# Vector engine's per-round setup in the scatter by source moved into the end of the preceding round, with the last round peeled

A Trainium2 kernel in raw Bass, reviewed for correctness before it was run.

## The reference

~~~python
import numpy as np
import jax
import jax.numpy as jnp
def _softmax(x, axis=-1):
    return jax.nn.softmax(x, axis=axis)
def _gelu(x):
    return jax.nn.gelu(x, approximate=True)
def _silu(x):
    return jax.nn.silu(x)
def _sigmoid(x):
    return jax.nn.sigmoid(x)
def _layernorm(x, axis=-1, eps=1e-05):
    m = jnp.mean(x, axis=axis, keepdims=True)
    v = jnp.var(x, axis=axis, keepdims=True)
    return (x - m) / jnp.sqrt(v + eps)
def _scatter_add(tgt, idx, src, axis=0):
    return tgt.at[idx].add(src)
def _segment_sum(src, seg, n):
    return jax.ops.segment_sum(src, seg, n)
kernel_name = 'mk_gnn_preln_d4_gnn_r8_81ebe8'
def setup_inputs(seed: int=0):
    np.random.seed(seed)
    _w = jnp.asarray
    def _rec_inputs():
        import jax
        import jax.numpy as jnp
        _gk = jax.random.key(seed)
        x = -0.000202 + 1 * jax.random.normal(jax.random.fold_in(_gk, 1), (12500, 64), jnp.float32)
        _s = jax.random.randint(jax.random.fold_in(_gk, 2), (100000,), 0, 12500, jnp.int32)
        _d = jax.random.randint(jax.random.fold_in(_gk, 3), (100000,), 0, 12500, jnp.int32)
        _loop = jnp.arange(12500, dtype=jnp.int32)
        src = jnp.concatenate([_s, _d, _loop])
        dst = jnp.concatenate([_d, _s, _loop])
        _o = jnp.argsort(dst, stable=True)
        src = src[_o]
        dst = dst[_o]
        edge_attr_64 = -5.16925e-05 + 1.00005 * jax.random.normal(jax.random.fold_in(_gk, 13), (212500, 64), jnp.float32)
        edge_weight = jax.random.uniform(jax.random.fold_in(_gk, 15), (212500,), jnp.float32, 0.0, 1)
        return (x, src, dst, edge_attr_64, edge_weight)
    x, src, dst, edge_attr_64, edge_weight = _rec_inputs()
    def _L0_gnn_setup():
        import jax, jax.numpy as jnp
        import numpy as np
        N = 12500
        E = 200000
        IN_F = 64
        OUT_F = 64
        BN_EPS = 1e-05
        def _t_o_inv_perm(n):
            idx = np.arange(n)
            p = idx * 4 % n + idx * 4 // n
            inv = np.empty(n, dtype=np.int64)
            inv[p] = idx
            return (p, inv)
        def make_hamilton(weight):
            r, i, j, k = jnp.split(weight, 4, axis=1)
            hamilton = jnp.concatenate([jnp.concatenate([r, -i, -j, -k], axis=1), jnp.concatenate([i, r, -k, j], axis=1), jnp.concatenate([j, k, r, -i], axis=1), jnp.concatenate([k, -j, i, r], axis=1)], axis=0)
            return hamilton
        key = jax.random.key(seed)
        ks = jax.random.split(key, 5)
        x = jax.random.normal(ks[0], (N, IN_F), dtype=jnp.float32)
        edge_row = jax.random.randint(ks[1], (E,), 0, N, dtype=jnp.int64)
        edge_col = jax.random.randint(ks[2], (E,), 0, N, dtype=jnp.int64)
        edge_val = jax.random.uniform(ks[3], (E,), dtype=jnp.float32)
        stdv = np.sqrt(6.0 / (IN_F // 4 + OUT_F))
        weight = jax.random.uniform(ks[4], (IN_F // 4, OUT_F), minval=-stdv, maxval=stdv, dtype=jnp.float32)
        gamma = jnp.ones((OUT_F,), dtype=jnp.float32)
        beta = jnp.zeros((OUT_F,), dtype=jnp.float32)
        return {'x': x, 'edge_row': edge_row, 'edge_col': edge_col, 'edge_val': edge_val, 'weight': weight, 'gamma': gamma, 'beta': beta}
    _L0_gnn_all = _L0_gnn_setup()
    _L0_gnn_in = {k: v for k, v in _L0_gnn_all.items() if k in ('weight', 'gamma', 'beta')}
    del _L0_gnn_all
    def _L1_gnn_setup():
        import jax, jax.numpy as jnp
        import numpy as np
        N_NODES = 12500
        N_EDGES = 156250
        D_IN = 64
        D_OUT = 64
        key = jax.random.key(seed)
        k1, k2, k3, k4 = jax.random.split(key, 4)
        features = jax.random.normal(k1, (N_NODES, D_IN), dtype=jnp.float32)
        limit = float(np.sqrt(6.0 / (D_IN + D_OUT)))
        weight = jax.random.uniform(k2, (D_IN, D_OUT), minval=-limit, maxval=limit, dtype=jnp.float32)
        bias = jnp.zeros((D_OUT,), dtype=jnp.float32)
        src = jax.random.randint(k3, (N_EDGES,), 0, N_NODES, dtype=jnp.int32)
        dst = jax.random.randint(k4, (N_EDGES,), 0, N_NODES, dtype=jnp.int32)
        return {'features': features, 'weight': weight, 'bias': bias, 'src': src, 'dst': dst, 'n_nodes': N_NODES}
    _L1_gnn_all = _L1_gnn_setup()
    _L1_gnn_in = {k: v for k, v in _L1_gnn_all.items() if k in ('weight', 'bias')}
    del _L1_gnn_all
    def _L2_gnn_setup():
        import jax, jax.numpy as jnp
        import numpy as np
        N_NODES = 12500
        N_EDGES = 200000
        D = 64
        key = jax.random.key(seed)
        ks = jax.random.split(key, 7)
        x = jax.random.normal(ks[0], (N_NODES, D), dtype=jnp.float32)
        edge_index = jax.random.randint(ks[1], (2, N_EDGES), 0, N_NODES, dtype=jnp.int64)
        edge_attr = jax.random.normal(ks[2], (N_EDGES, D), dtype=jnp.float32)
        s = 1.0 / np.sqrt(D)
        W1 = jax.random.normal(ks[3], (D, D), dtype=jnp.float32) * s
        b1 = jnp.zeros((D,), dtype=jnp.float32)
        W2 = jax.random.normal(ks[4], (D, D), dtype=jnp.float32) * s
        b2 = jnp.zeros((D,), dtype=jnp.float32)
        return {'x': x, 'edge_index': edge_index, 'edge_attr': edge_attr, 'W1': W1, 'b1': b1, 'W2': W2, 'b2': b2}
    _L2_gnn_all = _L2_gnn_setup()
    _L2_gnn_in = {k: v for k, v in _L2_gnn_all.items() if k in ('W1', 'b1', 'W2', 'b2')}
    del _L2_gnn_all
    def _L3_gnn_setup():
        import jax, jax.numpy as jnp
        import numpy as np
        EPS = 1e-05
        def _bn(h, g, b):
            m = h.mean(axis=0)
            v = ((h - m) ** 2).mean(axis=0)
            return (h - m) * jax.lax.rsqrt(v + EPS) * g + b
        key = jax.random.key(seed)
        ks = jax.random.split(key, 12)
        N, E, G = (6250, 100000, 16)
        Dn = De = Du = Dout = 64
        x = jax.random.normal(ks[0], (N, Dn), jnp.float32)
        edge_index = jax.random.randint(ks[1], (2, E), 0, N, jnp.int64)
        edge_attr = jax.random.normal(ks[2], (E, De), jnp.float32)
        u = jax.random.normal(ks[3], (G, Du), jnp.float32)
        batch = jnp.sort(jax.random.randint(ks[4], (N,), 0, G, jnp.int64))
        s = lambda k, i, o: jax.random.normal(k, (i, o), jnp.float32) * (1.0 / np.sqrt(i))
        return {'x': x, 'edge_index': edge_index, 'edge_attr': edge_attr, 'u': u, 'batch': batch, 'W1a': s(ks[5], Dn + De, Dout), 'g1a': jnp.ones((Dout,)), 'b1a': jnp.zeros((Dout,)), 'W1b': s(ks[6], Dout, Dout), 'g1b': jnp.ones((Dout,)), 'b1b': jnp.zeros((Dout,)), 'W2a': s(ks[7], Dn + Dout + Du, Dout), 'g2a': jnp.ones((Dout,)), 'b2a': jnp.zeros((Dout,)), 'W2b': s(ks[8], Dout, Dout), 'g2b': jnp.ones((Dout,)), 'b2b': jnp.zeros((Dout,))}
    _L3_gnn_all = _L3_gnn_setup()
    _L3_gnn_in = {k: v for k, v in _L3_gnn_all.items() if k in ('u', 'W1a', 'g1a', 'b1a', 'W1b', 'g1b', 'b1b', 'W2a', 'g2a', 'b2a', 'W2b', 'g2b', 'b2b')}
    del _L3_gnn_all
    return {'x': x, 'src': src, 'dst': dst, 'edge_attr_64': edge_attr_64, 'edge_weight': edge_weight, 'L0_gnn_weight': _L0_gnn_in['weight'], 'L0_gnn_gamma': _L0_gnn_in['gamma'], 'L0_gnn_beta': _L0_gnn_in['beta'], 'L1_gnn_weight': _L1_gnn_in['weight'], 'L1_gnn_bias': _L1_gnn_in['bias'], 'L2_gnn_W1': _L2_gnn_in['W1'], 'L2_gnn_b1': _L2_gnn_in['b1'], 'L2_gnn_W2': _L2_gnn_in['W2'], 'L2_gnn_b2': _L2_gnn_in['b2'], 'L3_gnn_u': _L3_gnn_in['u'], 'L3_gnn_W1a': _L3_gnn_in['W1a'], 'L3_gnn_g1a': _L3_gnn_in['g1a'], 'L3_gnn_b1a': _L3_gnn_in['b1a'], 'L3_gnn_W1b': _L3_gnn_in['W1b'], 'L3_gnn_g1b': _L3_gnn_in['g1b'], 'L3_gnn_b1b': _L3_gnn_in['b1b'], 'L3_gnn_W2a': _L3_gnn_in['W2a'], 'L3_gnn_g2a': _L3_gnn_in['g2a'], 'L3_gnn_b2a': _L3_gnn_in['b2a'], 'L3_gnn_W2b': _L3_gnn_in['W2b'], 'L3_gnn_g2b': _L3_gnn_in['g2b'], 'L3_gnn_b2b': _L3_gnn_in['b2b']}
def reference(x, src, dst, edge_attr_64, edge_weight, L0_gnn_weight, L0_gnn_gamma, L0_gnn_beta, L1_gnn_weight, L1_gnn_bias, L2_gnn_W1, L2_gnn_b1, L2_gnn_W2, L2_gnn_b2, L3_gnn_u, L3_gnn_W1a, L3_gnn_g1a, L3_gnn_b1a, L3_gnn_W1b, L3_gnn_g1b, L3_gnn_b1b, L3_gnn_W2a, L3_gnn_g2a, L3_gnn_b2a, L3_gnn_W2b, L3_gnn_g2b, L3_gnn_b2b):
    import jax
    import jax.numpy as jnp
    def _L0_gnn_ref(x, edge_row, edge_col, edge_val, weight, gamma, beta):
        import jax, jax.numpy as jnp
        import numpy as np
        N = 12500
        E = 200000
        IN_F = 64
        OUT_F = 64
        BN_EPS = 1e-05
        def _t_o_inv_perm(n):
            idx = np.arange(n)
            p = idx * 4 % n + idx * 4 // n
            inv = np.empty(n, dtype=np.int64)
            inv[p] = idx
            return (p, inv)
        def make_hamilton(weight):
            r, i, j, k = jnp.split(weight, 4, axis=1)
            hamilton = jnp.concatenate([jnp.concatenate([r, -i, -j, -k], axis=1), jnp.concatenate([i, r, -k, j], axis=1), jnp.concatenate([j, k, r, -i], axis=1), jnp.concatenate([k, -j, i, r], axis=1)], axis=0)
            return hamilton
        n_in = x.shape[1]
        n_out = weight.shape[1]
        hamilton = make_hamilton(weight)
        _, inv_in = _t_o_inv_perm(n_in)
        _, inv_out = _t_o_inv_perm(n_out)
        hamilton = hamilton[inv_in][:, inv_out]
        support = x @ hamilton
        msg = edge_val[:, None] * support[edge_col]
        out = jax.ops.segment_sum(msg, edge_row, num_segments=x.shape[0])
        mean = jnp.mean(out, axis=0)
        var = jnp.mean((out - mean) ** 2, axis=0)
        y = gamma * (out - mean) * jax.lax.rsqrt(var + BN_EPS) + beta
        return jnp.tanh(y)
    def _L1_gnn_ref(features, weight, bias, src, dst, n_nodes):
        import jax, jax.numpy as jnp
        import numpy as np
        N_NODES = 12500
        N_EDGES = 156250
        D_IN = 64
        D_OUT = 64
        ones_e = jnp.ones(src.shape[0], dtype=features.dtype)
        deg_out = jnp.maximum(jax.ops.segment_sum(ones_e, src, num_segments=n_nodes), 1.0)
        deg_in = jnp.maximum(jax.ops.segment_sum(ones_e, dst, num_segments=n_nodes), 1.0)
        h = features * (deg_out ** (-0.5))[:, None] @ weight
        rst = jax.ops.segment_sum(h[src], dst, num_segments=n_nodes)
        rst = rst * (deg_in ** (-0.5))[:, None] + bias
        return rst
    def _L2_gnn_ref(x, edge_index, edge_attr, W1, b1, W2, b2):
        import jax, jax.numpy as jnp
        import numpy as np
        N_NODES = 12500
        N_EDGES = 200000
        D = 64
        src = edge_index[0]
        dst = edge_index[1]
        msg = jax.nn.relu(x[src] + edge_attr)
        agg = jax.ops.segment_sum(msg, dst, num_segments=x.shape[0])
        h = x + agg
        h = jax.nn.relu(h @ W1 + b1)
        return h @ W2 + b2
    def _L3_gnn_ref(x, edge_index, edge_attr, u, batch, W1a, g1a, b1a, W1b, g1b, b1b, W2a, g2a, b2a, W2b, g2b, b2b):
        import jax, jax.numpy as jnp
        import numpy as np
        EPS = 1e-05
        def _bn(h, g, b):
            m = h.mean(axis=0)
            v = ((h - m) ** 2).mean(axis=0)
            return (h - m) * jax.lax.rsqrt(v + EPS) * g + b
        N = x.shape[0]
        row, col = (edge_index[0], edge_index[1])
        h = jnp.concatenate([x[col], edge_attr], axis=1)
        h = jax.nn.relu(_bn(h @ W1a, g1a, b1a))
        h = _bn(h @ W1b, g1b, b1b)
        seg = jax.ops.segment_sum(h, row, num_segments=N)
        cnt = jax.ops.segment_sum(jnp.ones((h.shape[0],), h.dtype), row, num_segments=N)
        agg = seg / jnp.maximum(cnt, 1.0)[:, None]
        h2 = jnp.concatenate([x, agg, u[batch]], axis=1)
        h2 = jax.nn.relu(_bn(h2 @ W2a, g2a, b2a))
        return _bn(h2 @ W2b, g2b, b2b)
    edge_index = jnp.stack([src, dst])
    batch0 = jnp.zeros((12500,), jnp.int32)
    h = jnp.maximum(_layernorm(x, axis=-1), 0.0)
    x = x + _L0_gnn_ref(h, src, dst, edge_weight, L0_gnn_weight, L0_gnn_gamma, L0_gnn_beta)
    h = jnp.maximum(_layernorm(x, axis=-1), 0.0)
    x = x + _L1_gnn_ref(h, L1_gnn_weight, L1_gnn_bias, src, dst, 12500)
    h = jnp.maximum(_layernorm(x, axis=-1), 0.0)
    x = x + _L2_gnn_ref(h, edge_index, edge_attr_64, L2_gnn_W1, L2_gnn_b1, L2_gnn_W2, L2_gnn_b2)
    h = jnp.maximum(_layernorm(x, axis=-1), 0.0)
    x = x + _L3_gnn_ref(h, edge_index, edge_attr_64, L3_gnn_u, batch0, L3_gnn_W1a, L3_gnn_g1a, L3_gnn_b1a, L3_gnn_W1b, L3_gnn_g1b, L3_gnn_b1b, L3_gnn_W2a, L3_gnn_g2a, L3_gnn_b2a, L3_gnn_W2b, L3_gnn_g2b, L3_gnn_b2b)
    return x
_drawn_inputs = setup_inputs
def setup_inputs(seed=0):
    import zlib
    import numpy as np
    out = dict(_drawn_inputs(seed))
    spreads = {'L0_gnn_gamma': (1.0, 0.6),
     'L0_gnn_beta': (0.0, 0.1),
     'L1_gnn_bias': (0.0, 0.1),
     'L2_gnn_b1': (0.0, 0.8),
     'L2_gnn_b2': (0.0, 0.718),
     'L3_gnn_g1a': (1.0, 0.6),
     'L3_gnn_b1a': (0.0, 0.8),
     'L3_gnn_g1b': (1.0, 0.6),
     'L3_gnn_b1b': (0.0, 0.8),
     'L3_gnn_g2a': (1.0, 0.6),
     'L3_gnn_b2a': (0.0, 0.8),
     'L3_gnn_g2b': (1.0, 0.6),
     'L3_gnn_b2b': (0.0, 0.753)}
    factors = {'L3_gnn_u': 8.0}
    for name, (base, spread) in spreads.items():
        noise = np.random.default_rng([zlib.crc32(name.encode()), seed]).standard_normal(out[name].shape)
        drawn = base * np.exp(spread * noise) if base else spread * noise
        out[name] = jnp.asarray(drawn.astype(out[name].dtype))
    for name, factor in factors.items():
        out[name] = (out[name] * factor).astype(out[name].dtype)
    return out
~~~

## The kernel before

This version passed the check below.

Parts that the change does not touch are left out, as marked.

~~~python
from contextlib import ExitStack
import concourse.bass as bass
from concourse import mybir
F32 = mybir.dt.float32
BF16 = mybir.dt.bfloat16
I32 = mybir.dt.int32
I16 = mybir.dt.int16
ALU = mybir.AluOpType
ACT = mybir.ActivationFunctionType
AX = mybir.AxisListType.X
ENG = mybir.EngineType
P = 128
N = 12500
E = 212500
D = 64
NB = -(-N // P)
NP = NB * P
LAST = N - (NB - 1) * P
NT = -(-E // P)
VALID = E - (NT - 1) * P
CH = 16
RING = 128
CHUNKS = RING // CH
UNIT = RING
TP = -(-NT // UNIT) * UNIT
ROUNDS = TP // UNIT
PAD = NP
LAG = 96
KS = TP + LAG
assert NT + NB - 1 <= KS
KC = -(-KS // P)
TS = 1760
GRAN = 4
assert TS * P >= E + (GRAN - 1) * NB + NB * (P - 1) and TS % 160 == 0
TRASH = TS * P
TSS = TS + -(-(TP * P - E) // P)
KT = -(-TS // P)
LEAST = -(-E // P)
GROUPS_D = 576
assert GROUPS_D * P * GRAN >= E + (GRAN - 1) * NB * NB + GRAN * NB * (P - 1)
TD = GROUPS_D * GRAN
TSX = -(-TS // P) * P
BLANK_ROW = TS * P
AIMED = 660
KD = -(-AIMED // P)
PARTS = 3 * D
# ... lines 47 to 50 left out
BODY_D = 24
BODIES_D = GROUPS_D // GRAN // BODY_D
GRAM_TILES = 12
TARGET_BANKS = 4
DEEP3 = 4
GRAM_TP = GROUPS_D // GRAN * GRAM_TILES
ROWS_N = GRAM_TP * P
assert ROWS_N >= E + (GRAN - 1) * NB + 2 * GRAN * P
ROWA = D + 1
BODY = 160
BODIES = TS // BODY
CB = 8
DEEP = 5
NOWHERE = NP - 1
LOW = 1e30
TAIL = 32
LOADS = 48
SLACK = 32
EARLY = SLACK - 4
PAIRS_EARLY = 56
BANK_COUNT = 8
BANK = 512
SPARE = NB + 2
BUCKETS = NB + 1
RW = D + 1
REC_LANE, REC_DST, REC_HID, REC_ATTR = RW, RW + 1, RW + 2, RW + 2 + D
REC = REC_ATTR + D
FIRST = RW + 2
SB = 16
Q = NB // 2
GP = 7
GROUPS = Q // GP
EPS = 1e-5
ACT_BUCKETS = 60
SHRUNK = 1 - 2.0 ** -17
BOTH = 2 * SPARE * RW
EXT = 3644
NODE = NB * RW
ARENA = 31104
SCRATCH = 4 * P + 2 * P + 4 * SPARE + 8
WEIGHTS = ("hamilton", "l1", "l2a", "l2b", "l3_h", "l3_b", "l3_x", "l3_agg", "l3_out")
VECTORS = ("gamma", "beta", "l2_b1", "l2_b2", "l3_u", "g2a", "b2a", "g2b", "b2b", "scale", "shift")
ROWS = ("l1_bias", "g1a", "b1a", "g1b", "b1b")
class Memory:
    pass
SERIAL = []
def new_semaphore(nc, name):
    SERIAL.append(name)
    return nc.alloc_semaphore(name=f"{name}_{len(SERIAL)}")
def sems(nc, *names):
    return {n: new_semaphore(nc, n) for n in names}
def ring(nc, name, n):
    return [new_semaphore(nc, f"{name}{i}_") for i in range(n)]
def node_rows(ap, lo, hi):
    return ap[lo * P:hi * P, :].rearrange("(b p) f -> p b f", p=P)
def allocate(nc, ctx):
    def sb(name, shape, dt=F32):
        return ctx.enter_context(nc.sbuf_tensor(name, shape, dt))
    def dram(name, shape, dt=F32):
        return nc.dram_tensor(name, shape, dt).ap()
# ... lines 111 to 251 left out
    m.banks = ctx.enter_context(nc.psum_tensor("banks", [P, 8 * 512], F32))
# ... lines 253 to 303 left out
def plan_edges(nc, m, a):
    with ExitStack() as ctx:
# ... lines 306 to 308 left out
        sb = lambda name, shape, dt=F32: ctx.enter_context(nc.sbuf_tensor(name, shape, dt))
# ... lines 310 to 327 left out
        sums = flat[:, TP:2 * TP].bitcast(I32)
        narrow = flat[:, 2 * TP:3 * TP].bitcast(BF16)[:, 0:TP]
        junk16 = flat[:, 2 * TP:3 * TP].bitcast(BF16)[:, TP:2 * TP]
        flat_i = m.work[:, 0:KC * P].bitcast(I32)
# ... lines 332 to 336 left out
        def _(sp):
# ... lines 338 to 343 left out
            sp.wait_ge(s["blank"], 5)
            sp.dma_start(sorted_tiles[:, LEAST:TS, :], m.blank_record[:, 0:REC].unsqueeze(1).to_broadcast([P, TS - LEAST, REC])
                         ).then_inc(s["filled"], 16)
            sp.dma_start(m.x[:, 0:NB - 1, :], node_rows(a["x"], 0, NB - 1)).then_inc(s["x_in"], 16)
# ... lines 348 to 385 left out
        def _(dve):
# ... lines 387 to 399 left out
            v.tensor_scalar(lane_i, src_i, P - 1, None, ALU.bitwise_and).then_inc(s["lane"], 1)
            v.tensor_scalar(sums, src_i, 7, None, ALU.arith_shift_right).then_inc(s["narrow"], 1)
            dve.wait_ge(s["narrow"], 1)
            v.tensor_copy(m.bucket[:, :], sums).then_inc(s["narrow"], 1)
            v.tensor_copy(narrow, sums).then_inc(s["narrow"], 1)
            v.tensor_scalar(bias[:, :], m.block_base[:, 0:BUCKETS], -1.0 / P, 0.5, ALU.mult, ALU.add).then_inc(s["narrow"], 1)
            dve.wait_ge(s["narrow"], 4)
            v.sem_inc(s["bias"], 1)
            dve.wait_ge(s["ends_in"], 16)
# ... lines 409 to 434 left out
            for b in range(1, first_act):
                dve.wait_ge(s["less"], b + 1)
                v.tensor_scalar(junk16, narrow, float(b), 0.0, ALU.is_lt, ALU.add,
                                accum_out=less[:, b:b + 1]).then_inc(s["less"], 1)
            dve.wait_ge(s["less"], first_act + 1)
# ... lines 440 to 485 left out
FILLED_EARLY = 24
def fill_blanks(nc, engine, kind, m, lo, hi):
    pairs = m.sorted.rearrange("(p t) f -> p (t f)", p=P)
    for b in range(lo, hi):
        if b % 8 == 0:
            last = run_values(nc, kind, m.last_tile[0:1, b:min(b + 8, hi)], TS - 1)
        engine.dma_start(pairs[:, bass.ds(last[b % 8] * REC, 2 * REC)], m.blank_record[:, :]).then_inc(m.filled, 16)
def layer_norm(nc, m, degrees=None, table=None, copy=None, fills=0):
    with ExitStack() as ctx:
# ... lines 495 to 498 left out
        halves = (slice(0, NB // 2), slice(NB // 2, NB))
        wide = lambda t: t.unsqueeze(2).to_broadcast([P, NB // 2, D])
        over, root = m.small[:, 0:NB], m.small[:, NB:2 * NB]
        block = ctx.enter_context(nc.Block())
        @block.vector
        def _(dve):
            v = nc.vector
            if degrees is not None:
                v.tensor_scalar(over, degrees[:, :], 1.0, None, ALU.max).then_inc(s["degree"], 1)
            for n, part in enumerate(halves):
# ... lines 509 to 512 left out
                v.tensor_tensor(centred[:, part, :], m.x[:, part, :], wide(m.stat[:, part]), ALU.add).then_inc(s["centred"], 1)
            if degrees is not None:
                dve.wait_ge(s["degree"], 2)
                v.reciprocal(over, root).then_inc(s["degree"], 1)
# ... lines 517 to 521 left out
            for n, part in enumerate(halves):
                dve.wait_ge(s["rooted"], n + 1)
                v.reciprocal(m.stat2[:, part], m.stat[:, part]).then_inc(s["variance"], 1)
                dve.wait_ge(s["variance"], 5 + n)
                if degrees is not None:
                    dve.wait_ge(s["degree"], 3 + n)
                    v.tensor_tensor(m.stat2[:, part], m.stat2[:, part], over[:, part], ALU.mult).then_inc(s["degree"], 1)
# ... lines 529 to 532 left out
        def _(act):
            if degrees is not None:
                act.wait_ge(s["degree"], 1)
                nc.scalar.activation(root, over, ACT.Sqrt).then_inc(s["degree"], 1)
# ... lines 537 to 539 left out
            for n, part in enumerate(halves):
                act.wait_ge(s["variance"], 2 * n + 2)
                nc.scalar.activation(m.stat[:, part], m.stat2[:, part], ACT.Sqrt).then_inc(s["rooted"], 1)
            if copy is not None:
                for n, part in enumerate(halves):
                    act.wait_ge(s["normed"], n + 1)
                    nc.scalar.activation(copy[:, part, :], to[:, part, :], ACT.Copy)
        if fills:
            @block.sync
            def _(sp):
                fill_blanks(nc, sp, ENG.SP, m, 0, fills)
        if table is not None:
            @block.sync
            def _(sp):
# ... lines 554 to 557 left out
BANKS = ((0, 4), (4, GP))
# ... lines 559 to 567 left out
def in_pairs(engine, units, body, lead=None):
    pairs = units // 2 if lead is None else (units - 1) // 2
    if lead is not None:
        lead(0, 0)
    with engine.Fori(0, pairs) as i:
        for n in range(2):
            if lead is not None:
                lead(i, n + 1)
            body(i, n)
    for u in range(2 * pairs, units):
        if lead is not None and u + 1 < units:
            lead(u // 2, u % 2 + 1)
        body(u // 2, u % 2)
# ... lines 581 to 585 left out
def node_product(nc, m, sources, weight, put, rows=None, low_beyond=False):
    with ExitStack() as ctx:
# ... lines 588 to 599 left out
        def _(pe):
            def turn(i, n):
# ... lines 602 to 604 left out
                for b, (lo, hi) in enumerate(BANKS):
                    for q in range(lo, hi):
                        last = nc.tensor.transpose(m.psum[n % 2 * 2 + b][:, (q - lo) * P:(q - lo + 1) * P],
                                                   m.together[n % 2][:, q * P:(q + 1) * P], m.ident[:, :])
                    last.then_inc(s["turned"], 1)
            def multiply(i, n):
                g = 2 * i + n
                pe.wait_ge(s["put"], two_before(g))
                for b, (lo, hi) in enumerate(BANKS):
                    pe.wait_ge(s["columns"], after(g, b + 1))
                    for q in range(lo, hi):
                        to = m.psum[4 + n * 2 + b][:, (q - lo) * P:(q - lo + 1) * P]
                        last = nc.tensor.matmul(to, m.turned[n][:, q * P:(q + 1) * P], weight[:, :], start=True, stop=True)
                    last.then_inc(s["product"], 1)
            pe.sem_inc(s["columns"], 4)
            pe.sem_inc(s["put"], 4)
# ... lines 621 to 633 left out
        def _(dve):
# ... lines 635 to 644 left out
            if low_beyond:
                dve.wait_ge(s["low"], 1)
                dve.wait_ge(s["put"], after(GROUPS - 1, 2))
                last = rows[:, (NB - 1) * D:NB * D]
                nc.vector.tensor_scalar(last, last, low, None, ALU.add).then_inc(s["low"], 1)
        if rows is not None:
            @block.sync
            def _(sp):
                table = m.table.rearrange("(b p) f -> p b f", p=P)
                size = 2 * GP
                def store(at, ready):
                    sp.wait_ge(s["put"], ready)
                    settle(sp)
                    sp.dma_start(table[:, bass.ds(at, size), :], rows[:, bass.ds(at * D, size * D)].rearrange("p (b f) -> p b f", f=D)
                                 ).then_inc(s["kept"], 16)
                with sp.Fori(0, GROUPS - 1) as g:
                    store(g * size, after(g, 2))
                if low_beyond:
# ... lines 663 to 667 left out
def row_over(m, b):
    lo, hi = BANKS[b]
    return m.shift_row[:, 0:D].unsqueeze(1).to_broadcast([P, 2 * (hi - lo), D])
def put_shifted_rows(nc, m, to):
    return lambda dve, partial, g, b, rows: nc.vector.tensor_tensor(group_of(to, g, *BANKS[b]), rows, row_over(m, b), ALU.add)
def put_shifted_rows_with_edges(nc, m, to):
    def put(dve, partial, g, b, rows):
        lo, hi = BANKS[b]
        has_edge = m.din[:, bass.ds(g * (2 * GP) + 2 * lo, 2 * (hi - lo))].unsqueeze(2).to_broadcast([P, 2 * (hi - lo), D])
        part = group_of(to, g, lo, hi)
        nc.vector.tensor_tensor(part, rows, row_over(m, b), ALU.add).then_inc(partial, 1)
# ... lines 679 to 691 left out
def scatter_by_source(nc, m, a):
    with ExitStack() as ctx:
# ... lines 694 to 698 left out
        scattered = ring(nc, "scattered", 2 * CH)
        s |= sems(nc, "rows_stored", "rows_back", "blocks_in", "blocks_known", "narrow")
        blocks_in, first_lane = m.scale_row[:, 0:RING].bitcast(I32), m.shift_row[:, 0:RING]
        numbers4, bucket16 = m.numbers4, m.bucket16
        block = ctx.enter_context(nc.Block())
        out = m.out_ring.rearrange("p (s f) -> p s f", f=REC)
# ... lines 705 to 708 left out
        QUAD = 4
        quads = RING // QUAD
        bank_of = lambda n: 5 + n % 2
        @block.sync
        def _(sp):
# ... lines 714 to 724 left out
            def both(i, c, more=True):
                if more and c == 1:
                    sp.wait_ge(s["blocks_known"], i + 2)
                    settle(sp)
# ... lines 729 to 731 left out
                rows(i + 1, c)
                sp.wait_ge(s["hid"], i * quads + (c + 1) * (CH // QUAD))
                settle(sp)
                attr(i, c + 2)
                h = c % 2
                for done in scattered[h * CH:(h + 1) * CH]:
                    sp.wait_ge(done, i * (16 * CHUNKS // 2) + (c + 2) // 2 * 16)
                settle(sp)
                sp.dma_start(out[:, h * CH:(h + 1) * CH, REC_ATTR:REC],
                             attr_tiles[:, bass.ds(i * RING + (c + 2) * CH, CH), :]).then_inc(rec_attr[h], 16)
            blocks(-1, RING - LAG)
            for c in range(CHUNKS):
                rows(0, c)
            sp.wait_ge(s["blocks_known"], 1)
            blocks(0)
            for c in range(2):
                attr(0, c)
                sp.dma_start(out[:, c * CH:(c + 1) * CH, REC_ATTR:REC], attr_tiles[:, c * CH:(c + 1) * CH, :]).then_inc(rec_attr[c], 16)
            for r in range(2):
                sp.dma_start(m.plan_rows[3 + r, 0:KT * P].rearrange("(c p) -> p c", p=P), m.sorted_i[:, r, :],
                             allow_slow_non_contiguous=True).then_inc(s["rows_stored"], 16)
            sp.wait_ge(s["rows_stored"], 32)
            for r, to in enumerate((m.sorted_block, m.sorted_bank[0:1, :])):
                sp.dma_start(to[:, 0:KT * P], m.plan_rows[3 + r, 0:KT * P].rearrange("(a k) -> a k", a=1)).then_inc(s["rows_back"], 16)
            with sp.Fori(0, ROUNDS - 1) as i:
                for c in range(CHUNKS):
                    both(i, c)
            for c in range(CHUNKS - 2):
                both(ROUNDS - 1, c, False)
            for c in range(CHUNKS):
                sp.wait_ge(rows_in[c], 16 * (ROUNDS + (1 if c < CHUNKS - 2 else 0)))
            sp.wait_ge(s["rows_back"], 32)
        @block.vector
        def _(dve):
            v = nc.vector
            v.memset(m.z_ring, 0.0).then_inc(s["blank"], 1)
            v.memset(out[:, :, D:RW], 1.0).then_inc(s["blank"], 1)
            v.memset(m.support[:, NB * D:SPARE * D], 0.0).then_inc(s["blank"], 1)
            dve.wait_ge(s["opened"], 1)
            v.tensor_copy(rank, m.counters[:, :]).then_inc(s["blank"], 1)
            v.tensor_copy(numbers4, m.iota_row[:, 0:BUCKETS].unsqueeze(2).to_broadcast([P, BUCKETS, QUAD])).then_inc(s["blank"], 1)
            v.memset(m.marks.rearrange("p q f s -> p (q f s)"), 0.0).then_inc(s["blank"], 1)
            dve.wait_ge(s["blank"], 6)
            v.sem_inc(s["cleared"], quads)
            v.sem_inc(s["placed"], 1)
            v.sem_inc(s["idx"], 2)
            v.sem_inc(s["onehot"], EARLY)
            v.sem_inc(s["z_added"], SLACK)
            def beats(i, first, ranks):
                slots = {}
                def know(first=0):
                    dve.wait_ge(s["blocks_in"], i * 16 + 32)
                    v.tensor_scalar(first_lane[:, first:RING], blocks_in[:, first:RING], float(P), m.lane_no[:, :], ALU.mult, ALU.add
                                    ).then_inc(s["blocks_known"], 1)
                    dve.wait_ge(s["blocks_known"], i + 2)
                def narrow():
                    v.tensor_copy(bucket16, m.bucket[:, bass.ds(i * RING, RING)]).then_inc(s["narrow"], 1)
                    dve.wait_ge(s["narrow"], i + 1)
                def mark(q):
                    v.tensor_tensor(m.marks[:, q % 2, 0:BUCKETS, :], numbers4,
                                    bucket16[:, q * QUAD:(q + 1) * QUAD].unsqueeze(1).to_broadcast([P, BUCKETS, QUAD]),
                                    ALU.is_equal).then_inc(s["marked"], 1)
                def place(j):
                    n = i * RING + j
                    dve.wait_ge(s["ranked"], n + 1)
                    if j % CH == 0:
                        dve.wait_ge(s["idx"], i * CHUNKS + j // CH + 1)
                    v.scalar_tensor_tensor(m.junk[:, j % 2, 0:BUCKETS], m.iota_row[:, 0:BUCKETS], m.bucket[:, bass.ds(n, 1)],
                                           rank, ALU.is_equal, ALU.mult,
                                           accum_out=m.place[:, j % (2 * CH):j % (2 * CH) + 1]).then_inc(s["placed"], 1)
                def aim(c):
                    h, to = c % 2 * CH, c % 4 * CH
                    turn = i * (3 * CHUNKS) + 3 * c
                    whole, lane, tile = (p[:, :] for p in m.place_i)
                    dve.wait_ge(s["placed"], i * RING + (c + 1) * CH + 1)
                    v.tensor_copy(whole, m.place[:, h:h + CH]).then_inc(s["moved"], 1)
                    dve.wait_ge(s["moved"], turn + 1)
                    v.tensor_scalar(lane, whole, P - 1, None, ALU.bitwise_and).then_inc(s["moved"], 1)
                    v.tensor_scalar(tile, whole, 7, None, ALU.arith_shift_right).then_inc(s["moved"], 1)
                    dve.wait_ge(s["row"], i * quads + c * (CH // QUAD) + PAIRS_EARLY)
                    dve.wait_ge(s["moved"], turn + 3)
                    v.scalar_tensor_tensor(m.idx[:, to:to + CH], lane, float(TSS), tile, ALU.mult, ALU.add).then_inc(s["idx"], 1)
                def match(j):
                    k = i * RING + LAG + j
                    if (LAG + j) % 8 == 0:
                        slots.update(enumerate(group(nc, ENG.DVE, m.plan, 2, k, RING - 1), j))
                    if (LAG + j) % CH == 0:
                        c = (LAG + j) // CH
                        dve.wait_ge(rows_in[c % CHUNKS], i * 16 + c // CHUNKS * 16 + 16)
                    dve.wait_ge(s["z"], ahead(k - 4, SLACK))
                    v.tensor_scalar(m.onehot[:, j % 4, :], m.row_ring[:, bass.ds(slots[j] * P, P)],
                                    first_lane[:, j:j + 1], None, ALU.is_equal).then_inc(s["onehot"], 1)
                def add(j):
                    k = i * RING + LAG + j
                    dve.wait_ge(s["z"], ahead(k, SLACK))
                    dve.wait_ge(s["z_added"], k + SLACK)
                    dve.wait_ge(s["cleared"], i * quads + (LAG + 2 + j + QUAD - 1) // QUAD)
                    z = m.z_ring[:, bass.ds(slots[j] * D, D)]
                    v.tensor_tensor(z, z, m.psum[j % 4][:, 0:D], ALU.add).then_inc(s["z_added"], 1)
                know(first)
                if ranks:
                    narrow()
                    mark(0)
                for j in range(first, RING + 2):
                    if ranks and j % QUAD == 1 and j // QUAD + 1 < quads:
                        mark(j // QUAD + 1)
                    if j < RING:
                        match(j)
                    if j >= first + 2:
                        add(j - 2)
                    if ranks and j < RING:
                        place(j)
                        if j % CH == CH - 1:
                            aim(j // CH)
            beats(-1, RING - LAG, False)
            with dve.Fori(0, ROUNDS) as i:
                beats(i, 0, True)
            v.sem_inc(s["z_added"], 1)
        @block.tensor
        def _(pe):
            pe.sem_inc(s["z"], SLACK)
            for to in (upto_block, rank):
                opened = nc.tensor.matmul(to, m.upto16[:, :], zero16[:, 0:BUCKETS], start=True, stop=False, skip_group_check=True)
            opened.then_inc(s["opened"], 1)
            pe.wait_ge(s["blank"], 6)
            def marks_of(j):
                return m.marks[:, j // QUAD % 2, 0:BUCKETS, j % QUAD]
            def count(i, j):
                n = i * RING + j
                if j % QUAD == 0:
                    pe.wait_ge(s["marked"], i * quads + j // QUAD + 1)
                pe.wait_ge(s["placed"], n + 1)
                nc.tensor.matmul(rank, m.from16[:, :], marks_of(j - 1), start=False, stop=False,
                                 skip_group_check=True)
                nc.tensor.matmul(rank, m.upto16[:, :], marks_of(j), start=False, stop=False,
                                 skip_group_check=True).then_inc(s["ranked"], 1)
                if j % QUAD == 0:
                    pe.wait_ge(s["below"], n + QUAD)
                nc.tensor.matmul(upto_block[0:BUCKETS, :], marks_of(j), m.below[:, j % 8, 0:BUCKETS], start=False, stop=False,
                                 skip_group_check=True).then_inc(s["held"], 1)
            def beats(i, first, with_pairs):
                blocks = {}
                for j in range(first, RING):
                    k = i * RING + LAG + j
                    if (LAG + j) % 8 == 0:
                        blocks.update(enumerate(group(nc, ENG.PE, m.plan, 0, k, SPARE - 1), j))
                    if with_pairs:
                        count(i, j)
                    pe.wait_ge(s["onehot"], ahead(k, EARLY))
                    pe.wait_ge(s["z_added"], ahead(k - 4, SLACK))
                    nc.tensor.matmul(m.psum[j % 4][:, 0:D], m.onehot[:, j % 4, :], m.support[:, bass.ds(blocks[j] * D, D)],
                                     start=True, stop=True).then_inc(s["z"], 1)
                    if with_pairs and j % QUAD == 2:
                        n, c = j // QUAD, j // CH
                        if j < CH * c + QUAD:
                            pe.wait_ge(attr_in[c % 2], i * (8 * CHUNKS) + c // 2 * 16 + 16)
                        pe.wait_ge(s["row"], i * quads + n - 1 + PAIRS_EARLY)
                        for e in range(QUAD // 2):
                            pair = (QUAD // 2 * n + e) % (CH // 2)
                            product = nc.tensor.matmul(m.psum[bank_of(n)][:, e * P:(e + 1) * P],
                                                       m.pair_ring[c % 2][:, pair * P:(pair + 1) * P],
                                                       m.w_pair[:, :], start=True, stop=True)
                        product.then_inc(s["hid"], 1)
            beats(-1, RING - LAG, False)
            with pe.Fori(0, ROUNDS) as i:
                beats(i, 0, True)
            pe.wait_ge(s["placed"], TP + 1)
            for to in (rank, upto_block):
# ... lines 900 to 902 left out
        def _(act):
            a_ = nc.scalar
            act.sem_inc(s["row"], PAIRS_EARLY)
            def compare(i, n):
                for e in range(QUAD):
                    t = i * RING + QUAD * n + e
                    a_.activation(m.below[:, (QUAD * n + e) % 8, 0:BUCKETS], m.base16[:, 0:BUCKETS], ACT.Sign,
                                  bias=m.pack[:, bass.ds(t, 1), 1], scale=-SHRUNK).then_inc(s["below"], 1)
            def quad(i, first=False, last=False):
                for n in range(quads):
                    j, q = QUAD * n, i * quads + n
                    if not last or n + 2 < quads:
                        act.wait_ge(s["held"], i * RING + j + QUAD)
                        compare(i, n + 2)
# ... lines 917 to 920 left out
                    for e in range(QUAD):
                        if not first or j >= 2 * CH:
                            act.wait_ge(scattered[slot + e], i * (16 * RING // (2 * CH)) + j // (2 * CH) * 16)
                        settle(act)
# ... lines 925 to 931 left out
                    act.wait_ge(s["scaled"], q + 1)
                    a_.activation(z, m.zero[:, 0:1].to_broadcast([P, QUAD * D]), ACT.Copy).then_inc(s["cleared"], 1)
            act.wait_ge(m.filled, 16 * FILLED_EARLY)
            fill_blanks(nc, act, ENG.Activation, m, FILLED_EARLY, NB)
            for n in range(2):
                compare(0, n)
            quad(0, first=True)
            with act.Fori(1, ROUNDS - 1) as i:
                quad(i)
            quad(ROUNDS - 1, last=True)
        @block.gpsimd
        def _(pool):
            pool.wait_ge(m.filled, 16 * NB)
            with pool.Fori(0, ROUNDS) as i:
                for j in range(RING):
                    slot = j % (2 * CH)
# ... lines 948 to 950 left out
                    if j % QUAD == 0:
                        pool.wait_ge(s["row"], i * quads + j // QUAD + 1 + PAIRS_EARLY)
                        settle(pool)
                    nc.gpsimd.indirect_dma_start(m.sorted, bass.IndirectOffsetOnAxis(ap=m.idx[:, j % (4 * CH):j % (4 * CH) + 1], axis=0),
# ... lines 955 to 958 left out
def sum_by_source(nc, m, sums):
    with ExitStack() as ctx:
# ... lines 961 to 976 left out
        def _(sp):
            with sp.Fori(0, BODIES) as i:
                for c in range(chunks):
                    n = i * chunks + c
# ... lines 981 to 983 left out
                    for half in range(0, SB, CB):
                        last = bounded_values(nc, ENG.SP, m.sorted_block[:, bass.ds(n * SB + half + CB - 1, 1)], NB)[0]
                        sp.wait_ge(s["evacuated"], last + 1)
                        sp.sem_inc(s["room"], CB)
        @block.vector
        def _(dve):
# ... lines 990 to 992 left out
            v.memset(m.dst_sorted[:, TS:TSX], float(NOWHERE))
            v.tensor_copy(m.numbers16[:, :, :], m.iota_row[:, :].unsqueeze(2).to_broadcast([P, P, CB])).then_inc(s["blank"], 1)
            v.sem_inc(s["rest"], 1)
            dve.wait_ge(s["blank"], 2)
            v.sem_inc(s["evacuated"], BANK_COUNT)
            with dve.Fori(0, BODIES) as i:
                for c in range(chunks):
                    n = i * chunks + c
                    dve.wait_ge(rec_in[c % DEEP], arrived(i, c))
                    dve.wait_ge(s["summed"], n * SB + SB)
                    lanes = m.lanes_sorted[:, bass.ds(n * SB, SB)]
                    v.tensor_copy(lanes.unsqueeze(2), rings[:, 0, tiles(c), REC_LANE:REC_LANE + 1]).then_inc(s["lanes"], 1)
                    v.tensor_copy(m.dst_sorted[:, bass.ds(n * SB, SB)].unsqueeze(2), rings[:, 0, tiles(c), REC_DST:REC_DST + 1]
                                  ).then_inc(s["targets"], 1)
                    v.tensor_tensor(value(c, 1), value(c, 0), part(c, 0), ALU.subtract).then_inc(s["rest"], 1)
                    dve.wait_ge(s["lanes"], n + 1)
                    v.tensor_tensor(m.onehot16[:, c % DEEP, :, :, :], m.numbers16[:, :, :].unsqueeze(1).to_broadcast([P, SB // CB, P, CB]),
                                    lanes.rearrange("p (h s) -> p h s", s=CB).unsqueeze(2).to_broadcast([P, SB // CB, P, CB]),
                                    ALU.is_equal).then_inc(s["onehot"], 1)
                    dve.wait_ge(s["targets"], n + 1)
# ... lines 1013 to 1015 left out
        def _(pe):
            pe.sem_inc(s["summed"], early)
            with pe.Fori(0, BODIES) as i:
                for c in range(chunks):
                    n = i * chunks + c
# ... lines 1021 to 1034 left out
        def _(act):
            a = nc.scalar
            act.sem_inc(s["whole"], BANK_COUNT)
            for b in range(NB):
# ... lines 1039 to 1044 left out
                act.wait_ge(s["copied"], b + 1)
                a.activation(m.banks[:, bank_of(b)], m.zero[:, 0:1].to_broadcast([P, width]), ACT.Copy).then_inc(s["evacuated"], 1)
        @block.gpsimd
        def _(pool):
# ... lines 1049 to 1056 left out
            pool.wait_ge(s["whole"], BANK_COUNT + NB)
            g.tensor_copy(m.dout[:, :].unsqueeze(2), sums[:, :, D:RW])
def plan_targets(nc, m):
    with ExitStack() as ctx:
        s = sems(nc, "made", "turned", "numbers", "stored", "back", "clear", "known", "picked", "chosen")
        sb = lambda name, shape, dt=F32: ctx.enter_context(nc.sbuf_tensor(name, shape, dt))
# ... lines 1063 to 1184 left out
def split_parts(nc, m, with_lanes):
    with ExitStack() as ctx:
# ... lines 1187 to 1192 left out
        QUAD = BANK
# ... lines 1194 to 1231 left out
def expand_by_source(nc, m, layer):
    with ExitStack() as ctx:
# ... lines 1234 to 1238 left out
        chunks = BODY // SB
        assert chunks % 5 == 0 and chunks % 2 == 0
        records = m.sorted.rearrange("(p t) f -> p t f", p=P)
        to_dram = m.expanded2 if layer == 2 else m.expanded3
# ... lines 1243 to 1245 left out
        SET = 6
        FOUND = 2 * PARTS
        HALF = SB // 2
# ... lines 1249 to 1253 left out
        def _(sp):
# ... lines 1255 to 1280 left out
            for c in range(5):
                lanes(c, c)
                if layer == 3:
                    attr(c, c)
            with sp.Fori(0, BODIES - 1) as i:
                for c in range(chunks):
                    step(i * chunks + c, c, "all")
# ... lines 1288 to 1408 left out
        if layer == 2:
            @block.gpsimd
            def _(pool):
                def body(i, first):
                    for c in range(chunks):
# ... lines 1414 to 1416 left out
                        nc.gpsimd.tensor_copy(m.row_out[:, c % 5, :, DST2:DST2 + 1],
                                              m.dst_sorted[:, bass.ds((i * chunks + c) * SB, SB)].unsqueeze(2)).then_inc(s["dst"], 1)
                body(0, True)
                with pool.Fori(1, BODIES) as i:
# ... lines 1421 to 1424 left out
def sum_by_target(nc, m, a, layer):
    with ExitStack() as ctx:
# ... lines 1427 to 1441 left out
        FIRST_ATTR = 200
# ... lines 1443 to 1454 left out
        AIM = 4
# ... lines 1456 to 1458 left out
        SHARE = NB // (BODIES_D + 1)
        assert SHARE * (BODIES_D + 1) == NB
        @block.sync
        def _(sp):
# ... lines 1463 to 1467 left out
            with sp.Fori(0, BODIES_D) as i:
                for c in range(BODY_D):
# ... lines 1470 to 1484 left out
                    last = bounded_values(nc, ENG.SP, m.target_block[:, bass.ds(n * groups + groups - 1, 1)], NB)[0]
                    sp.wait_ge(s["evacuated"], last + 1)
                    sp.sem_inc(s["room"], 1)
            if layer == 3:
# ... lines 1489 to 1602 left out
        def _(act):
            a_ = nc.scalar
            for b in range(NB):
# ... lines 1606 to 1621 left out
                act.wait_ge(s["copied"], b + 1)
                a_.activation(m.banks[:, bank:bank + used], m.zero[:, 0:1].to_broadcast([P, used]), ACT.Copy).then_inc(s["evacuated"], 1)
            if layer == 2:
                for done in attr_out:
# ... lines 1626 to 1641 left out
def sum_messages_by_target(nc, m, a):
    with ExitStack() as ctx:
# ... lines 1644 to 1662 left out
        AIM = 4
# ... lines 1664 to 1667 left out
        def _(sp):
            attrs = a["attr_t"]
            size = GRAM_TILES * D
            with sp.Fori(0, BODIES_D) as i:
                for c in range(BODY_D):
# ... lines 1673 to 1676 left out
                    last = bounded_values(nc, ENG.SP, m.target_block[:, bass.ds(n * groups + groups - 1, 1)], NB)[0]
                    sp.wait_ge(s["evacuated"], last + 1)
                    sp.sem_inc(s["room"], 1)
            sp.wait_ge(s["whole"], 1)
# ... lines 1681 to 1717 left out
        def _(pe):
# ... lines 1719 to 1754 left out
            def banks_of(n):
                return run_values(nc, ENG.PE, m.target_bank[:, bass.ds(n * groups, groups)], (TARGET_BANKS - 1) * BANK)
            def body(i, first, last):
                for c in range(BODY_D):
                    n = i * BODY_D + c
# ... lines 1760 to 1777 left out
        def _(act):
            a_ = nc.scalar
            for b in range(NB):
# ... lines 1781 to 1786 left out
                act.wait_ge(s["copied"], b + 1)
                a_.activation(m.banks[:, bank:bank + width], m.zero[:, 0:1].to_broadcast([P, width]), ACT.Copy).then_inc(s["evacuated"], 1)
        @block.gpsimd
        def _(pool):
# ... lines 1791 to 1802 left out
def gather_by_source(nc, m):
    with ExitStack() as ctx:
# ... lines 1805 to 1807 left out
        GRAM = 4
        lanes, scale = m.psum[7][:, 0:P], m.psum[7][:, P:P + D]
        hid_of = lambda n: m.psum[5 + n % 2][:, :].rearrange("p (s f) -> p s f", f=D)
        SLOTS = 5 * CB
# ... lines 1812 to 1948 left out
def columns_of(nc, m, terms, to, func=ACT.Copy, bias=None, stats=False):
    T = len(terms)
    assert T <= 2
    units = GROUPS * T
    with ExitStack() as ctx:
# ... lines 1954 to 1968 left out
        def _(pe):
            def turn(i, n):
# ... lines 1971 to 1973 left out
                for b, (lo, hi) in enumerate(BANKS):
                    for q in range(lo, hi):
                        last = nc.tensor.transpose(m.psum[n % 2 * 2 + b][:, (q - lo) * P:(q - lo + 1) * P],
                                                   m.together[n % 2][:, q * P:(q + 1) * P], m.ident[:, :])
                    last.then_inc(s["turned"], 1)
            def multiply(i, n):
                u, g, t = place(i, n)
# ... lines 1981 to 2064 left out
def add_columns(nc, m, frm, norm=None, out=None):
    with ExitStack() as ctx:
# ... lines 2067 to 2099 left out
        def _(pe):
            def body(i, n):
# ... lines 2102 to 2104 left out
                for b, (lo, hi) in enumerate(BANKS):
                    for q in range(lo, hi):
                        last = nc.tensor.transpose(m.psum[n * 2 + b][:, (q - lo) * P:(q - lo + 1) * P],
                                                   m.together[n][:, q * P:(q + 1) * P], m.ident[:, :])
                    last.then_inc(s["turned"], 1)
            pe.sem_inc(s["put"], 4)
            in_pairs(pe, GROUPS, body)
# ... lines 2112 to 2163 left out
def finish_second_layer(nc, m):
    with ExitStack() as ctx:
# ... lines 2166 to 2170 left out
        def _(dve):
            v = nc.vector
            v.tensor_copy(m.din[:, :].unsqueeze(2), sums[:, :, D:RW]).then_inc(s["step"], 1)
            dve.wait_ge(s["step"], 1)
            v.tensor_scalar(m.stat[:, :], m.din[:, :], 1.0, None, ALU.max).then_inc(s["step"], 1)
# ... lines 2176 to 2209 left out
def norm_of_edge_input(nc, m):
    with ExitStack() as ctx:
# ... lines 2212 to 2273 left out
        def _(pe):
# ... lines 2275 to 2277 left out
            def body(i, n):
# ... lines 2279 to 2281 left out
                for b in range(2 * GP):
                    last = nc.tensor.matmul(m.psum[0][0:RW, 0:P], m.counted[n][:, b * RW:(b + 1) * RW],
                                            m.both[:, bass.ds(g * (2 * GP * 2 * D) + b * 2 * D, 2 * D)],
                                            start=False, stop=False, skip_group_check=True)
                last.then_inc(s["group"], 1)
            in_pairs(pe, GROUPS, body)
            nc.tensor.matmul(m.psum[0][0:RW, 0:P], m.zero[:, 0:RW], m.ones[:, :], start=False, stop=True,
# ... lines 2289 to 2337 left out
def gnn_stack(nc, a, out):
    with ExitStack() as ctx:
# ... lines 2340 to 2346 left out
        with nc.cleanup_on_exit():
            m.filled = new_semaphore(nc, "filled")
# ... lines 2349 to 2389 left out
_SHAPE = (N, D)
def kernel(**inputs):
# ... lines 2392 to 2397 left out
    def give(name, array):
        array = np.ascontiguousarray(array)
        arrays[f"in_{name}"] = array
        given[name] = nc.dram_tensor(f"in_{name}", array.shape, mybir.dt.from_np(array.dtype), kind="ExternalInput").ap()
# ... lines 2402 to 2431 left out
    out = nc.dram_tensor("out_0", _SHAPE, F32, kind="ExternalOutput").ap()
# ... lines 2433 to 2436 left out
~~~

## The change

Each round of `scatter_by_source` opened with three Vector steps: turning block numbers into `first_lane`, copying the round's buckets into `bucket16`, and marking the first quad. The new version runs these for round i+1 inside the last beats of round i, so the Tensor engine finds its first marks ready and the round boundary no longer stalls. The lead-in round prepares round 0, and the final round is written out after the loop because it has nothing to prepare.

~~~diff
--- before.py
+++ after.py
@@ -776,21 +776,22 @@
             v.sem_inc(s["placed"], 1)
             v.sem_inc(s["idx"], 2)
             v.sem_inc(s["onehot"], EARLY)
             v.sem_inc(s["z_added"], SLACK)
-            def beats(i, first, ranks):
+            def beats(i, first, ranks, last=False):
                 slots = {}
-                def know(first=0):
+                def know(i, first=0):
                     dve.wait_ge(s["blocks_in"], i * 16 + 32)
                     v.tensor_scalar(first_lane[:, first:RING], blocks_in[:, first:RING], float(P), m.lane_no[:, :], ALU.mult, ALU.add
                                     ).then_inc(s["blocks_known"], 1)
                     dve.wait_ge(s["blocks_known"], i + 2)
-                def narrow():
+                def narrow(i):
                     v.tensor_copy(bucket16, m.bucket[:, bass.ds(i * RING, RING)]).then_inc(s["narrow"], 1)
                     dve.wait_ge(s["narrow"], i + 1)
                 def mark(q):
+                    at = q % quads * QUAD
                     v.tensor_tensor(m.marks[:, q % 2, 0:BUCKETS, :], numbers4,
-                                    bucket16[:, q * QUAD:(q + 1) * QUAD].unsqueeze(1).to_broadcast([P, BUCKETS, QUAD]),
+                                    bucket16[:, at:at + QUAD].unsqueeze(1).to_broadcast([P, BUCKETS, QUAD]),
                                     ALU.is_equal).then_inc(s["marked"], 1)
                 def place(j):
                     n = i * RING + j
                     dve.wait_ge(s["ranked"], n + 1)
@@ -827,26 +828,31 @@
                     dve.wait_ge(s["z_added"], k + SLACK)
                     dve.wait_ge(s["cleared"], i * quads + (LAG + 2 + j + QUAD - 1) // QUAD)
                     z = m.z_ring[:, bass.ds(slots[j] * D, D)]
                     v.tensor_tensor(z, z, m.psum[j % 4][:, 0:D], ALU.add).then_inc(s["z_added"], 1)
-                know(first)
-                if ranks:
-                    narrow()
-                    mark(0)
+                if not ranks:
+                    know(i, first)
                 for j in range(first, RING + 2):
-                    if ranks and j % QUAD == 1 and j // QUAD + 1 < quads:
+                    if j == RING - 5 and not last:
+                        narrow(i + 1)
+                    if ranks and j < RING and j % QUAD == 1 and not (last and j // QUAD + 1 == quads):
                         mark(j // QUAD + 1)
+                    if not ranks and j == RING - 3:
+                        mark(0)
                     if j < RING:
                         match(j)
+                    if j == RING - 1 and not last:
+                        know(i + 1)
                     if j >= first + 2:
                         add(j - 2)
                     if ranks and j < RING:
                         place(j)
                         if j % CH == CH - 1:
                             aim(j // CH)
             beats(-1, RING - LAG, False)
-            with dve.Fori(0, ROUNDS) as i:
+            with dve.Fori(0, ROUNDS - 1) as i:
                 beats(i, 0, True)
+            beats(ROUNDS - 1, 0, True, last=True)
             v.sem_inc(s["z_added"], 1)
         @block.tensor
         def _(pe):
             pe.sem_inc(s["z"], SLACK)
~~~

## The check

The check is the build for the chip, then a run in the instruction-level simulator with its race detector on. The run must end, and the outputs must be finite and agree with the reference within bounds. The ways it can end:

A. it passes
B. a data race: two accesses to the same memory (SBUF, PSUM or DRAM) that nothing orders, a PSUM bank conflict among them
C. a semaphore race: a wait that different increments can meet, or an increment or clear that is not ordered with a wait and can change what the wait sees
D. deadlock or hang: instructions wait on each other for ever, whether the build finds the cycle, the simulator stops, or the run times out
E. NaN or inf turns up in an output or on the way
F. wrong values: finite, but they differ from the reference by more than the check allows
G. a read of memory that was never written or still holds another tile's data, or an access out of bounds
H. the build refuses the kernel: no space, an operand or instruction that the hardware rules do not allow, or a check of the builder such as low-precision accumulation
I. the chip stops the program with an error

## The review, before the run

**Counts.**
- ROUNDS is 13 (TP = 1664), and `quads` is 32.
- `narrow(0)` runs in the lead-in round. `narrow(i + 1)` raises the semaphore to i+2 and waits for i+2. The final round adds none. Safe.
- `marked`: `mark(0)` in the lead-in gives 1. In round i, j = 1, 5, …, 121 give quads 1 to 31, and j = 125 gives `mark(32)`, making (i+1)·32+1. That is what `count(i+1, 0)` waits for. The `j < RING` test keeps j = 129 out, and the final round skips `mark(32)`. Safe.
- `blocks_known`: `know(-1)` gives 1 and `know(i+1)` gives i+3, matching its own wait and SP's `i + 2` for the following load. Safe.

**Deadlock.** `know(i+1)` needs `blocks_in` at (i+1)·16+32. SP loads those blocks in `both(i, 1)`, which needs `know(i)` and chunk 0 of round i. In the same call SP then loads `rows(i + 1, 1)`, which `match` needs at about j = 48. SP is therefore past that load well before j = 127. `both` with `more` runs for i up to ROUNDS-2, exactly as often as `know(i + 1)` in the loop. No cycle.

**`marks`.** `mark(32)` uses slot 0, last holding quad 30. Its last reader is `count(124)` through `marks_of(j - 1)`. `place(124)` has waited for that beat's `ranked`, so the write at j = 125 is ordered. Slot 1 still holds quad 31 for `marks_of(-1)` of the next round, and it is rewritten only after `place(0)`. Safe.

**`bucket16`.** `mark(31)` at j = 121 is the last reader for the round. `narrow(i + 1)` writes at j = 123. In between, `place(122)` waits for `ranked`. The Tensor engine gives that only after `place(121)` has completed, and `place(121)` was issued after `mark(31)`. With in-order completion on Vector, the write is ordered. `mark(32)` reads after `narrow`'s own wait. The index `q % quads * QUAD` gives 0. Safe.

**`first_lane`, the least trusted place.** `match(j)` reads `first_lane[:, j:j + 1]` as a per-partition scalar. The new `if j == RING - 1 and not last: know(i + 1)` follows `match(127)` directly and overwrites all 128 columns.

Its only wait before the write is on `blocks_in`, a DMA that does not depend on `match(126)` or `match(127)`. `place(126)` waits for a `ranked` that proves `place(125)` finished, so matches up to 125 are covered. The wait inside `match(127)` is on `z` for k-4. The reads by matches 126 and 127 are therefore followed by the overwrite with only program order between them.

Formerly `know` came after `add(126)` and `add(127)`. Their waits on `z` came back through the Tensor engine from `onehot`, so both reads were ordered.

The kernel elsewhere spends a semaphore on what looks like this same hazard. The Scalar engine runs `act.wait_ge(s["scaled"], q + 1)` before clearing `z`, and `act.wait_ge(s["copied"], b + 1)` before clearing a bank. The Trainium skill's VectorE page says the drain between Vector instructions is not a visibility fence. It measures read-after-write there, not write-after-read, so in-order issue may keep the values right on silicon. A detector wanting a completed read before an overlapping write would report this at the first boundary, with `know(0)` in the lead-in round.

**Peeling.** `beats(ROUNDS - 1, …)` uses Python integers, as `beats(-1, …)` already does. `bass.ds((i + 1) * RING, RING)` ends at TP at most. The second unrolled copy needs more instructions and `group` values, a small build risk.

**Values.** Operands and arithmetic are unchanged. `numbers4` and the zeroed `marks` are covered by `blank` at 6 before the lead-in. No uninitialised read was found.

The open question is whether the detector accepts program order alone for a write after a read on one engine. The explicit waits elsewhere suggest it does not.

Chances: A 0.40, B 0.49, C 0.02, D 0.03, E 0.005, F 0.02, G 0.01, H 0.02, I 0.005

Forecast: B

## The result

The version failed with a data race.

~~~text
RaceCondition: Single-core race (core 0)
WRITE(shift_row) without proper synchronization with prior op READ(shift_row) which is DVE instruction #353, but this WRITE is only synchronized with DVE instructions through #352.
Prior Instruction I-3859 : DVE TensorScalarPtr out=[dt.float32@edge_tables_set+6912:[[7832, 128], [1, 128]]] in=[dt.int16@arena_set:R[DVE_tmp_3866][[62208, 128], [1, 128]], dt.float32@shift_row_set+126:[[128, 128], [1, 1]]] op0=AluOpType.is_equal reverse0=False op1=AluOpType.bypass reverse1=False apply_transpose=False is_tensor_scalar_addr=False is_scalar_tensor_tensor=False is_tensor_tensor_scan=False negate_second_output=False  update:S[onehot_50]++1
Current Instruction I-3891 : DVE TensorScalarPtr wait:S[blocks_in_113]>=32 out=[dt.float32@shift_row_set:[[128, 128], [1, 128]]] in=[dt.int32@scale_row_set:[[128, 128], [1, 128]], 128, dt.float32@lane_no_set:[[1, 128], [1, 1]]] op0=AluOpType.mult reverse0=False op1=AluOpType.add reverse1=False apply_transpose=False is_tensor_scalar_addr=False is_scalar_tensor_tensor=False is_tensor_tensor_scan=False negate_second_output=False  update:S[blocks_known_114]++1
~~~

## The repair

A later version passed the same check. Against the failing version:

~~~diff
--- before.py
+++ after.py
@@ -834,26 +834,26 @@
                 for j in range(first, RING + 2):
                     if j == RING - 5 and not last:
                         narrow(i + 1)
                     if ranks and j < RING and j % QUAD == 1 and not (last and j // QUAD + 1 == quads):
                         mark(j // QUAD + 1)
                     if not ranks and j == RING - 3:
                         mark(0)
                     if j < RING:
                         match(j)
-                    if j == RING - 1 and not last:
-                        know(i + 1)
                     if j >= first + 2:
                         add(j - 2)
                     if ranks and j < RING:
                         place(j)
                         if j % CH == CH - 1:
                             aim(j // CH)
+                if not last:
+                    know(i + 1)
             beats(-1, RING - LAG, False)
             with dve.Fori(0, ROUNDS - 1) as i:
                 beats(i, 0, True)
             beats(ROUNDS - 1, 0, True, last=True)
             v.sem_inc(s["z_added"], 1)
         @block.tensor
         def _(pe):
             pe.sem_inc(s["z"], SLACK)
             for to in (upto_block, rank):
~~~

## Which parts matter

Each of these was run through the same check:

- only the part of the repair at lines 843 to 844 (from `if j == RING - 1 and not last:`) of the failing version: read memory that it had not written, or went out of bounds ("RuntimeError: Attempt to read data for sbuf tensor shift_row (id: 25) accessed memory that's uninitialized")
- only the part of the repair at lines 851 to 851 (from `beats(-1, RING - LAG, False)`) of the failing version: failed with a data race, as before

## Why

The fault is the place where the change put the next round's `know`:

`if j == RING - 1 and not last:` / `know(i + 1)`

These lines stand at j = 127, directly after `match(j)`. `match(j)` reads `first_lane[:, j:j + 1]`, and `first_lane` is `m.shift_row[:, 0:RING]`. `know(i + 1)` is called with `first = 0`, so it rewrites all 128 columns.

The message identifies both operations. The prior read is at `shift_row_set+126`, one column, which is `match(126)`. The write covers columns 0 to 127 and carries `wait:S[blocks_in_113]>=32`. `know(i)` waits for `i * 16 + 32`, so 32 means `know(0)`. That call is made inside the lead-in `beats(-1, RING - LAG, False)`.

In the lead-in, `place` does not run, so the order around the write is `match(125)`, `add(123)`, `match(126)`, `add(124)`, `match(127)`, `know(0)`. `add(124)` has `dve.wait_ge(s["z_added"], k + SLACK)`. The semaphore starts at SLACK and each add raises it by one, so this wait proves that `add(123)` and everything issued before it has finished.

The next DVE instruction, `match(126)`, is not covered. Neither its own semaphore nor `blocks_in` orders it before `know(0)`. This fits the text "only synchronized with DVE instructions through #352", with the read as #353. `match(127)` stands in the same position but is not the one reported.

The message does not cover later rounds. By the code, `know(i + 1)` stands equally close to matches 126 and 127 there.

The repair deletes the early call and puts `if not last: know(i + 1)` after the loop over j. The call then follows `add(127)` at j = 129. That add waits until `add(126)`, issued at j = 128 after `match(127)`, has finished. Every read of `first_lane` is then proved complete. This is a cure, because the write now stands behind real waits, in the order the version before the change had.

The runs of the parts separate the two halves:
- **Deletion alone** removes the racing write, and the run fails instead with "accessed memory that's uninitialized" in `shift_row`. The lead-in's own `know(i, first)` writes only columns 32 to 127, and nothing prepares round 0.
- **Added call alone** leaves the early write in place and still races.

The deletion removes the fault, and the added call supplies the write that was deleted with it.

The moves of `narrow` and `mark`, the `q % quads` index and the peeled last round all remain in the version that passed, so none of them caused the failure.

## On a chip

Nothing shown settles whether this does harm on a chip. The Trainium skill's VectorE page measures stale data without a semaphore only for a read after a write on that engine, while this is a write after a read, so in-order issue may keep the values right.

## The review in hindsight

The review was right, and this step decided it: "Its only wait before the write is on `blocks_in`, a DMA that does not depend on `match(126)` or `match(127)`." It listed the reads that no wait proved complete, and it placed the first report at `know(0)` in the lead-in.

One supporting sentence does not fit that place. "`place(126)` waits for a `ranked` that proves `place(125)` finished, so matches up to 125 are covered" holds only in rounds with `ranks` set, and the lead-in runs no `place`. There the cover comes from the `z_added` wait in `add(124)`. The boundary happens to be the same, so the conclusion stood.

The remaining doubt was whether the detector accepts program order for a write after a read on one engine. The run shows that it does not on the Vector engine.

## What to carry to other kernels

When setup for the next trip is hoisted into the end of the current one, list the last readers of each buffer it overwrites, and find the wait that proves each of them complete. The race detector used here did not accept program order alone on the Vector engine as ordering between a read and a later overlapping write. Check the lead-in separately from the steady rounds, because waits that exist only in the steady body do not protect it. If the hoisted call is moved again, make sure that the first trip still has its buffer written in full.
